# A change to a kernel

A Trainium2 kernel in raw Bass. Each change is traced through the code before it is run; then its result is given, and at the end why.

## The inputs

From the reference program:

~~~python
kernel_name = 'mk_cond_resid_d4_seqx_r4_582bd2'
~~~

The reference program's inputs, by name, type and shape:

~~~text
x: float32 [16, 256, 256]
condB_tauraws: float32 [16]
cond_256: float32 [16, 64]
condB_bn2: float32 [16]
cond_1024: float32 [16, 256]
itok_B_0_2: int32 [16]
fside_Bx8_0: float32 [16, 8]
condB_sharedgateprob: float32 [16]
itok_B_0_7: int32 [16]
L0_cond_tau_ctx: float32 []
L0_cond_Wg: float32 [256, 512]
L0_cond_bg: float32 [256]
L0_cond_Wn1: float32 [64, 256]
L0_cond_bn1: float32 [64]
L0_cond_Wsoma: float32 [256, 256]
L0_cond_bsoma: float32 [256]
L0_cond_Wtemp: float32 [256, 256]
L0_cond_btemp: float32 [256]
L0_cond_Wout: float32 [256, 256]
L0_cond_gamma: float32 [256]
L0_cond_beta: float32 [256]
L1_cond_W1: float32 [256, 64]
L1_cond_b1: float32 [64]
L1_cond_v: float32 [64]
L2_cond_Wg: float32 [8, 256, 1024]
L2_cond_Wu: float32 [8, 256, 1024]
L2_cond_Wd: float32 [8, 1024, 256]
L2_cond_Sg: float32 [256, 1024]
L2_cond_Su: float32 [256, 1024]
L2_cond_Sd: float32 [1024, 256]
L3_cond_W1: float32 [256, 1024]
L3_cond_b1: float32 [1024]
L3_cond_W2: float32 [1024, 192]
L3_cond_b2: float32 [192]
L3_cond_We: float32 [8, 1024, 64]
L3_cond_be: float32 [8, 64]
~~~

## The kernel

This version passes the check below. Parts that the changes do not touch are left out, as marked.

~~~python
from contextlib import ExitStack
import concourse.bass as bass
from concourse import mybir
P = 128
B, S, D = 16, 256, 256
T = B * S
DH = D // P
BB = 2
BT = BB * S
NBLK = T // BT
ND = 16
NE, F = 8, 1024
FC = F // P
# ... lines 14 to 16 left out
LONE = 4
# ... lines 18 to 38 left out
NACC = 4
NEG = -1e30
STEPS, CHUNKS = [], []
for k, (e, blocks) in enumerate(RUNS):
    first = len(CHUNKS) if k >= LONE else k * FC
# ... lines 44 to 73 left out
    return 2.4 if FIRST_USE[STEPS[i][3]] == i else 3.4
ON_PE = {2, 3, 4, 5, 27, 31, 33, 38, 39, 41, 44, 46} | set(range(7, 7 + ND))
def order():
# ... lines 77 to 88 stand in the diff
    rest = []
    lanes = [[(b, s, j) for b in range(NBLK) for j in range(PIECES)] for s in range(BB)]
    had = [0.0, LAG]
    for s, n in ((0, PIECES), (1, ahead)):
# ... lines 93 to 187 left out
    out.append(("late", queue[-1]))
    while queue:
        back()
    return out
# ... lines 192 to 198 stand in the diff
               "max", "top", "xT_lo", "den", "rden", "prob", "probT_lo", "res"])
SIDE_POOL = [f"add{d}" for d in range(1, ND)]
SPLITS = {"x_hi", "ctx_hi", "t_hi", "p_hi", "q_hi", "x_lo", "ctx_lo", "t_lo", "p_lo", "q_lo", "xT_lo", "probT_lo"}
def at(stages, s, b, name):
    plain = [x for x in stages if x not in SPLITS]
    if s == 0 and "soma" in plain:
        plain.remove("soma")
        plain.insert(plain.index("mix1" if "mix1" in plain else "alpha") + 1, "soma")
# ... lines 207 to 218 stand in the diff
    AX = mybir.AxisListType.X
    ctx = ExitStack()
    with ctx:
        def sb(name, shape, dt=fp32):
            return ctx.enter_context(nc.sbuf_tensor(name, shape, dt))
        def sem(name):
            return ctx.enter_context(nc.semaphore(name))
# ... lines 226 to 236 left out
        acc = [sb(f"acc{i}", [P, DH, BT]) for i in range(NACC)]
# ... lines 238 to 242 left out
        ema = [sb(f"ema{s}", [P, DH, S]) for s in range(BB)]
        gated = [sb(f"gated{s}", [P, DH, S]) for s in range(BB)]
# ... lines 245 to 247 left out
        small = [sb(f"small{s}", [P, S]) for s in range(BB)]
        mod_pair = [sb(f"mod_pair{s}", [P, S], f32r) for s in range(BB)]
        stat = [sb(f"stat{s}", [P, S]) for s in range(BB)]
# ... lines 251 to 254 left out
        top = [sb(f"top{s}", [P, 2]) for s in range(BB)]
        den = [sb(f"den{s}", [P, 2]) for s in range(BB)]
        NSPLIT = 10 * D + 2 * A
# ... lines 258 to 265 stand in the diff
                side_hi[:, at_:at_ + halves * width], side_lo[:, at_:at_ + halves * width], plain)]
        wg, wtemp, wsoma, wout, wn1 = (weight(a, n, w) for a, n, w in (
            (0, 4, D), (4 * D, 2, D), (6 * D, 2, D), (8 * D, 2, D), (10 * D, 2, A)))
        wa1_t = sb("wa1", [P, DH, P])
        v128 = sb("v128", [P, vec128.shape[1]])
        bg, bsoma, btemp = v128[:, 0:2], v128[:, 2:4], v128[:, 4:6]
        gamma, beta, b1h, b2a = v128[:, 6:8], v128[:, 8:10], v128[:, 10:18], v128[:, 18:19]
        b2b = v128[:, 19:20]
# ... lines 274 to 280 stand in the diff
        sel = sb("sel", [P, ND], f32r)
        mean_w = sb("mean_w", [P, P], f32r)
        row_sum = sb("row_sum", [P, DH])
        eps = sb("eps", [P, 1])
        junk = sb("junk", [P, 3])
        bl = sb("bl", [P, DH, ND])
        bl_top = sb("bl_top", [P, DH])
        bl_sum = sb("bl_sum", [P, DH])
        tau = sb("tau", [P, ND + 1])
        alpha = sb("alpha", [P, ND + 1])
        typ_i = sb("typ_i", [P, B], i32)
# ... lines 292 to 298 stand in the diff
        ex_i = sb("ex_i", [P, B], i32)
        ex_f = sb("ex_f", [P, 2, B])
        ex_row = sb("ex_row", [P, B], u32)
# ... lines 302 to 321 stand in the diff
        s_hhi, s_hlo, s_down, s_acc = sem("hidden_hi"), sem("hidden_lo"), sem("down"), sem("acc")
        ORDER = order()
        SPLIT_AT = {}
# ... lines 325 to 331 left out
        def f(t):
            return t.bitcast(fp32)
        def su(stages, name):
            return stages.index(name) + 1
        def pe_at(s, b, name):
            return at(SIDE_PE, s, b, name)
        def act_at(s, b, name):
            return at(SIDE_ACT, s, b, name)
        def dve_at(s, b, name):
            return at(SIDE_DVE, s, b, name)
# ... lines 342 to 351 left out
        def _(sp):
# ... lines 353 to 355 left out
            def fetch(n):
# ... lines 357 to 359 left out
                if n >= NRAW:
                    sp.wait_ge(s_wlo, n - NRAW + 1)
                raw = w_raw[n % NRAW]
                if e == HEAD:
                    sp.dma_start(raw[:, 0:HROW], head_chunks[c]).then_inc(s_raw[n % NRAW], 16)
                else:
                    sp.dma_start(raw[:], chunks[e, c]).then_inc(s_raw[n % NRAW], 16)
            def fetch_plain(n):
                if n >= NLONE:
                    return
                if n >= PSLOTS:
# ... lines 371 to 388 stand in the diff
                fetch(n)
            for x in ORDER:
                if x[0] == "side" and x[3] == 0 and x[1] + 1 < NBLK:
                    _, b, s, _ = x
                    if b:
                        sp.wait_ge(l_dve[s], dve_at(s, b - 1, "res"))
# ... lines 395 to 403 left out
            for i in range(NACC):
                sp.wait_ge(s_y[i], 16 * (NBLK // NACC))
        @block.tensor
        def _(pe):
            mm = nc.tensor.matmul
            def plain_sum(out, pairs):
                for i, (w, x) in enumerate(pairs):
                    last = mm(out, w, x, start=i == 0, stop=i == len(pairs) - 1)
                return last
            def exact_sum(out, quads, start=True, stop=True, lone=True):
                for i, (wh, wl, xh, xl) in enumerate(quads):
                    end = stop and i == len(quads) - 1
                    mm(out, wh, xl, start=start and i == 0, stop=False, skip_group_check=not lone)
# ... lines 417 to 424 stand in the diff
                    else:
                        last = exact_sum(both[:, h, :], [(w[0][:, k, c], w[1][:, k, c], *x) for k, x in enumerate(xs)])
                return last
            def side(b, s, j):
                ps, both = ps_side[s], ps_both[s]
                X, sm = x_in[s][b % 2], small[s]
                one = [(X[:, h, :],) if b == 0 else (one_hi[s][:, h, :], one_lo[s][:, h, :]) for h in range(DH)]
                two = [(ema[s][:, h, :],) if b == 0 else (two_hi[s][:, h, :], two_lo[s][:, h, :]) for h in range(DH)]
                tk = [(temporal[s][:, h, :],) if b == 0 else one[h] for h in range(DH)]
                pk = [(trace[s][0][:, h, :],) if b == 0 else two[h] for h in range(DH)]
                lead = b == 0 and s == 0
                if j == 2:
                    if b == 0:
                        pe.wait_ge(s_x[s][0], x_at(0))
                        pe.wait_ge(s_sidew[2], 16)
                        last = plain_sum(ps[0:A, 0:S], [(wn1[2][:, k, :], one[k][0]) for k in range(DH)])
                    else:
                        pe.wait_ge(l_dve[s], dve_at(s, b, "x_lo"))
                        last = exact_sum(ps[0:A, 0:S], [(wn1[0][:, k, :], wn1[1][:, k, :], *one[k]) for k in range(DH)])
                    last.then_inc(l_pe[s], 1)
                elif j == 3:
                    if b == 0:
                        pe.wait_ge(s_sidew[1], 16)
# ... lines 448 to 455 stand in the diff
                    if b == 0:
                        pe.wait_ge(s_sidew[0], 16)
# ... lines 458 to 466 stand in the diff
                        if not lead:
                            pe.wait_ge(l_act[s], act_at(s, b, "alpha"))
                        pe.wait_ge(l_dve[s], dve_at(s, b, "modpair"))
                        if b == 0:
                            pe.wait_ge(su_dve, su(SETUP_DVE, "small"))
                    elif not lead:
                        pe.wait_ge(l_dve[s], dve_at(s, b, f"scan{d - 1}"))
                    elif d > 1:
                        pe.wait_ge(l_dve[s], dve_at(s, b, f"mul{d - 2}"))
                    mm((lead_mix[d % 2] if lead else ps)[:, 0:S], sel[:, d:d + 1].broadcast_to([P, P]), mod_pair[s][:],
                       start=True, stop=True).then_inc(l_pe[s], 1)
                elif j == 27:
                    pe.wait_ge(l_dve[s], dve_at(s, b, f"scan{ND - 1}" if b == 0 else "t_lo"))
                    if b == 0:
                        pe.wait_ge(l_pool[s], pool_at(s, b, f"add{ND - 1}"))
                        pe.wait_ge(l_act[s], act_at(s, b, "soma"))
                    project(both, wtemp, b, tk).then_inc(l_pe[s], 1)
# ... lines 484 to 495 stand in the diff
                    last.then_inc(l_pe[s], 1)
                elif j == 38:
# ... lines 498 to 504 stand in the diff
                    pe.wait_ge(l_act[s], act_at(s, b, "attn"))
                    mm(ps[:, 0:S], v_col.broadcast_to([P, P]), sm[:], start=True, stop=True).then_inc(l_pe[s], 1)
                elif j == 41:
                    pe.wait_ge(l_dve[s], dve_at(s, b, "sc0"))
# ... lines 509 to 512 left out
                    last.then_inc(l_pe[s], 1)
                elif j == 44:
                    pe.wait_ge(l_dve[s], dve_at(s, b, "prob"))
# ... lines 516 to 596 left out
            for x in ORDER:
                if x[0] == "side":
                    side(*x[1:])
                elif x[0] == "front":
                    (front_plain if x[1] < NLONE else front)(x[1])
# ... lines 602 to 614 stand in the diff
                        else:
                            act.wait_ge(su_act, su(SETUP_ACT, "blexp0"))
                        activate(bl[:, h, :], bl[:, h, :], ACT.Exp, bias=bl_top[:, h:h + 1],
                                 accum_out=bl_sum[:, h:h + 1]).then_inc(su_act, 1)
                elif j == "part0":
                    act.wait_ge(s_sidew[0], 16)
                    activate(side_hi[:, 0:4 * D], stage[0], ACT.Copy).then_inc(su_act, 1)
                elif j == "part1":
# ... lines 623 to 629 stand in the diff
                X = x_in[s][b % 2]
                lead = b == 0 and s == 0
                if j == 0 and b:
                    act.wait_ge(s_x[s][b % 2], x_at(b))
                    act.wait_ge(l_pe[s], pe_at(s, b - 1, "pooled"))
                    activate(one_hi[s][:], X[:], ACT.Copy).then_inc(l_act[s], 1)
                elif j == 1 and b:
                    act.wait_ge(l_dve[s], dve_at(s, b, "ctx"))
# ... lines 638 to 644 stand in the diff
                    act.wait_ge(l_pe[s], pe_at(s, b, "soma"))
                    for h in range(DH):
                        last = activate(soma[s][:, h, :], both[:, h, :], ACT.Gelu, bias=bsoma[:, h:h + 1])
                    last.then_inc(l_act[s], 1)
                elif j == 4:
                    if b == 0:
                        act.wait_ge(su_dve, su(SETUP_DVE, "small"))
                    act.wait_ge(l_pe[s], pe_at(s, b, "mod"))
                    activate(stat[s][0:ND, :], ps[0:ND, 0:S], ACT.Tanh, bias=bn2_half[:], scale=0.5).then_inc(l_act[s], 1)
                elif j == 5:
                    act.wait_ge(l_pe[s], pe_at(s, b, "gate"))
                    for h in range(DH):
                        last = activate(gated[s][:, h, :], (lead_gate if lead else both)[:, h, :], ACT.Tanh,
                                        bias=half128[:, h:h + 1], scale=0.5)
# ... lines 659 to 663 left out
                elif j == 25 and b:
                    act.wait_ge(l_pool[s], pool_at(s, b, f"add{ND - 1}"))
                    activate(one_hi[s][:], temporal[s][:], ACT.Copy).then_inc(l_act[s], 1)
                elif j == 27:
                    act.wait_ge(l_pe[s], pe_at(s, b, "tgate"))
                    if b == 0:
                        act.wait_ge(l_pool[s], pool_at(s, b, f"add{ND - 1}"))
                    for h in range(DH):
                        last = activate(trace[s][0][:, h, :], both[:, h, :], ACT.Tanh,
                                        bias=half128[:, 2 + h:3 + h], scale=0.5)
                    last.then_inc(l_act[s], 1)
                elif j == 29 and b:
                    act.wait_ge(l_dve[s], dve_at(s, b, "prod"))
# ... lines 677 to 693 stand in the diff
                    act.wait_ge(l_pe[s], pe_at(s, b, "attn"))
                    activate(small[s][0:A, :], ps[0:A, 0:S], ACT.Tanh, bias=ba1[0:A]).then_inc(l_act[s], 1)
                elif j == 41:
                    act.wait_ge(l_dve[s], dve_at(s, b, "top"))
# ... lines 698 to 704 left out
                    act.wait_ge(l_pe[s], pe_at(s, b, "xT"))
# ... lines 706 to 740 left out
            def front(i):
# ... lines 742 to 748 left out
                if e == HEAD:
                    activate(h[:], ps_gate[i % 2][:], ACT.Gelu, bias=b1h[:, c:c + 1]).then_inc(s_act, 1)
                else:
                    activate(h[:, tok], ps_gate[i % 2][:, tok], ACT.Silu).then_inc(s_act, 1)
            def late(i):
# ... lines 754 to 756 left out
                else:
                    act.wait_ge(s_hid, UPS[i])
                if i >= NLONE + DEPTH:
# ... lines 760 to 770 stand in the diff
                if x[0] == "side":
                    side(*x[1:])
                elif x[0] == "setup":
                    setup(x[1])
# ... lines 775 to 780 left out
                elif x[0] == "late" and x[1] >= NLONE:
                    late(x[1])
        @block.vector
        def _(dve):
            V, TS, TT, STT = nc.vector, nc.vector.tensor_scalar, nc.vector.tensor_tensor, nc.vector.scalar_tensor_tensor
# ... lines 786 to 814 stand in the diff
                    for h in range(DH):
                        last = TS(bl[:, h, :], bl[:, h, :], bl_sum[:, h:h + 1], 0.5, ALU.mult, ALU.mult)
                    last.then_inc(su_dve, 1)
                elif j == "part1":
                    dve.wait_ge(su_act, su(SETUP_ACT, "hi4"))
                    TT(side_lo[:, 4 * D:8 * D], stage[1], f(side_hi[:, 4 * D:8 * D]), ALU.subtract).then_inc(su_dve, 1)
# ... lines 821 to 856 stand in the diff
            def side(b, s, j):
                ps, both = ps_side[s], ps_both[s]
                q = b * BB + s
                X, x1, cen, mod = x_in[s][b % 2], temporal[s], ema[s], stat[s][0:ND, :]
                score, prob = trace[s][0:2]
                lead = b == 0 and s == 0
                def mine(name):
                    dve.wait_ge(l_dve[s], dve_at(s, b, name))
# ... lines 865 to 919 left out
                elif j == 32 and b:
                    dve.wait_ge(l_act[s], act_at(s, b, "q_hi"))
                    TT(one_lo[s][:], gated[s][:], f(one_hi[s][:]), ALU.subtract).then_inc(l_dve[s], 1)
                elif j == 34:
                    dve.wait_ge(l_act[s], act_at(s, b, "std"))
                    V.reciprocal(stat[s][:], stat[s][:]).then_inc(l_dve[s], 1)
                elif j == 35:
                    mine("rstd")
                    TT(cen[:], cen[:], stat[s][:].unsqueeze(1).broadcast_to([P, DH, S]), ALU.mult).then_inc(l_dve[s], 1)
                elif j == 36:
                    mine("norm")
                    for h in range(DH):
                        last = TS(cen[:, h, :], cen[:, h, :], gamma[:, h:h + 1], beta[:, h:h + 1], ALU.mult, ALU.add)
                    last.then_inc(l_dve[s], 1)
# ... lines 934 to 939 stand in the diff
                    mine("sc0")
                    STT(score[:], mask[:, 1], pen[:, 1, q:q + 1], score[:], ALU.mult, ALU.add).then_inc(l_dve[s], 1)
                    mine("sc1")
                    for jh in range(2):
                        diagonal = score[:, jh, jh * P:(jh + 1) * P]
                        last = STT(diagonal, idn[:], pen[:, 2, q:q + 1], diagonal, ALU.mult, ALU.add)
                    last.then_inc(l_dve[s], 1)
                elif j == 40:
                    mine("score")
                    V.tensor_reduce(top[s][:], score[:], AX, ALU.max).then_inc(l_dve[s], 1)
                    mine("max")
                    TS(top[s][:], top[s][:], -1.0, None, ALU.mult).then_inc(l_dve[s], 1)
                elif j == 42:
# ... lines 953 to 957 left out
                    TT(den[s][:], den[s][:], cnt[:, q, :], ALU.mult).then_inc(l_dve[s], 1)
                    mine("den")
                    V.reciprocal(den[s][:], den[s][:]).then_inc(l_dve[s], 1)
# ... lines 961 to 964 left out
                elif j == 45 and b:
                    dve.wait_ge(l_act[s], act_at(s, b, "probT"))
                    TT(two_lo[s][:], both, f(two_hi[s][:]), ALU.subtract).then_inc(l_dve[s], 1)
                elif j == 46:
# ... lines 969 to 976 stand in the diff
                e, b, c = CHUNKS[n]
                k, raw = n % WSLOTS, w_raw[n % NRAW]
                dve.wait_ge(s_whi, n + 1)
                def lo(cols, src):
                    return TT(w_lo[k][:, cols], src, f(w_hi[k][:, cols]), ALU.subtract)
# ... lines 982 to 1006 left out
            def back(i):
# ... lines 1008 to 1010 left out
                X = acc[b % NACC]
# ... lines 1012 to 1023 left out
                else:
                    STT(X[:, 0, :], ps_out[:, 0, :], b2a, X[:, 0, :], ALU.add, ALU.add)
                    for s in range(BB):
                        q, tok = b * BB + s, slice(s * S, (s + 1) * S)
                        last = STT(X[:, 1, tok], ps_out[:, 1, tok], bias_b[:, q:q + 1], X[:, 1, tok], ALU.add, ALU.add)
                last.then_inc(s_acc, 1)
            last_close = {}
            for s in range(BB):
# ... lines 1032 to 1039 stand in the diff
            TS(alpha[:], alpha[:], 1.0, None, ALU.add).then_inc(su_dve, 1)
            done("alpha1")
            V.reciprocal(alpha[:], alpha[:]).then_inc(su_dve, 1)
            for x in ORDER:
# ... lines 1044 to 1050 left out
                    split(*x[1:])
                elif x[0] == "front":
                    front(x[1])
                elif x[0] == "back":
# ... lines 1055 to 1063 stand in the diff
                    i, q = b % 2 * BB + s, b * BB + s
                    nc.gpsimd.indirect_dma_start(
                        out=we_in[i][:], out_offset=None, in_=we_rows[:],
                        in_offset=bass.IndirectOffsetOnAxis(ap=ex_row[:, q:q + 1], axis=0)).then_inc(s_we[i], 16)
            def side(b, s, j):
                if 9 <= j < 8 + ND:
                    d = j - 8
                    pool.wait_ge(l_dve[s], dve_at(s, b, f"scan{d}"))
                    if d > 1:
                        pool.wait_ge(l_pool[s], pool_at(s, b, f"add{d - 1}"))
                    nc.gpsimd.tensor_tensor(temporal[s][:], temporal[s][:], trace[s][d % 3][:],
                                            ALU.add).then_inc(l_pool[s], 1)
            def late(i):
                tok = tokens(STEPS[i][4])
                pool.wait_ge(s_hhi, i - NLONE + 1)
                nc.gpsimd.tensor_tensor(hid_lo[i % DEPTH][:, tok], hid[i % 3][:, tok], f(hid_hi[i % DEPTH][:, tok]),
                                        ALU.subtract).then_inc(s_hlo, 1)
# ... lines 1081 to 1086 stand in the diff
                    late(x[1])
                elif x[0] == "cut" and CHUNKS[x[1]][0] == HEAD and CHUNKS[x[1]][2] == FC - 1:
                    b = CHUNKS[x[1]][1]
                    if b + 2 < NBLK:
                        gather(b + 2)
def kernel(**inputs):
# ... lines 1093 to 1096 left out
    def rows(w):
# ... lines 1098 to 1103 left out
    def tall(w):
        return np.concatenate([w, np.zeros((P - w.shape[0], w.shape[1]), w.dtype)], 0)
    def chunk_rows(gate, up, down):
        first = [w.reshape(DH, P, FC, P).transpose(2, 1, 0, 3).reshape(FC, P, DH * P) for w in (gate, up)]
        return np.concatenate(first + [down.reshape(FC, P, D)], axis=2)
    gs = [chunk_rows(g["L2_cond_Wg"][e], g["L2_cond_Wu"][e], g["L2_cond_Wd"][e]) for e in range(NE)]
    gs.append(chunk_rows(g["L2_cond_Sg"], g["L2_cond_Su"], g["L2_cond_Sd"]))
    w1 = g["L3_cond_W1"].reshape(DH, P, FC, P).transpose(2, 1, 0, 3).reshape(FC, P, DH * P)
    w2 = g["L3_cond_W2"].reshape(FC, P, NSH)
    head = np.concatenate([w1, w2], axis=2)
# ... lines 1114 to 1120 stand in the diff
    b2 = g["L3_cond_b2"]
    b2b = np.zeros((P,), f32)
    b2b[:PART] = b2[P:]
    arrays = {
        "xT": g["x"].reshape(T, D).T,
        "chunks": np.stack(gs),
        "head_chunks": head,
        "sidew": np.concatenate([rows(g["L0_cond_Wg"].T), rows(g["L0_cond_Wtemp"].T), rows(g["L0_cond_Wsoma"].T),
# ... lines 1129 to 1138 stand in the diff
        "be_pad": be_pad,
        "blendT": rows(g["cond_1024"].T).reshape(P, DH, ND),
        "taus": np.concatenate([g["condB_tauraws"], g["L0_cond_tau_ctx"].reshape(1)]),
        "types": g["itok_B_0_2"],
# ... lines 1143 to 1150 stand in the diff
    for name, arr in arrays.items():
        arr = np.ascontiguousarray(arr)
        maps[f"in_{name}"] = arr
        args.append(nc.dram_tensor(f"in_{name}", arr.shape, mybir.dt.from_np(arr.dtype), kind="ExternalInput").ap())
    args.append(nc.dram_tensor("out_yT", (D, T), mybir.dt.float32, kind="ExternalOutput").ap())
# ... lines 1156 to 1158 left out
~~~

## The check

Each version is built for the chip and then run in the instruction-level simulator with its race detector on. The run must end, and the outputs must be finite and agree with the reference within bounds. A version can fail by a data race, a semaphore race, a deadlock, NaN or inf, wrong values, a read of memory that it has not written, or a refusal by the build. The simulator fills memory that was never written with NaN and refuses most reads of bytes that still belong to an earlier tile.

## Change 1, to the kernel above

~~~diff
--- before.py
+++ after.py
@@ -77,12 +77,14 @@
     out = []
     cut = 0
     first = [0, 2, 4, 5, 6, 7, 8, 3] + list(range(9, PIECES))
-    fill = {11: 2, 12: 1, 13: 1, 15: 1, 17: 1, 19: 1, 22: 1, 28: 1, 36: 1, 40: 1, 44: 1}
-    ahead = 0
-    for j in first:
+    fill = {11: 1, 12: 1, 13: 1, 15: 1, 17: 1, 22: 2, 28: 2, 36: 1, 40: 1, 44: 1}
+    ahead = 2
+    out += [("setup", "blend"), ("side", 0, 0, 0), ("side", 0, 0, 2), ("setup", "weights"), ("side", 0, 1, 0),
+            ("setup", "centre"), ("setup", "route")]
+    for j in first[2:]:
         out.append(("side", 0, 0, j))
-        if j in (0, 22, 28, 36):
-            out.append(("setup", {0: "blend", 22: "centre", 28: "route", 36: "bias"}[j]))
+        if j == 36:
+            out.append(("setup", "bias"))
         for _ in range(fill.get(j, 0)):
             out.append(("side", 0, 1, ahead))
             ahead += 1
@@ -192,7 +194,7 @@
 SIDE_PE = (["h1", "soma", "mod", "gate"] + [f"mix{d}" for d in range(ND)]
            + ["tgate", "proj", "var", "attn", "score", "xT", "probT", "pooled"])
 SIDE_ACT = (["x_hi", "ctx_hi", "h1", "soma", "mod", "gate", "alpha",
-             "t_hi", "tgate", "p_hi", "cen", "sq", "q_hi", "std", "attn", "exp", "xT", "probT"])
+             "t_hi", "tgate", "p_hi", "sq", "q_hi", "cen", "std", "attn", "exp", "xT", "probT"])
 SIDE_DVE = (["ctx", "x_lo", "ctx_lo", "mod", "mod_hi", "modpair", "gated"]
             + [f"{what}{d}" for d in range(ND) for what in ("mul", "scan")]
             + ["t_lo", "prod", "p_lo", "q_lo", "rstd", "norm", "affine", "x1", "sc0", "sc1", "score",
@@ -207,12 +209,13 @@
     if b == 0:
         return plain.index(name) + 1
     return len(plain) + (b - 1) * len(stages) + stages.index(name) + 1
-SETUP_DVE = ["memsets", "mean", "alpha1", "alpha", "small", "blmax", "bltop", "blsum", "blend", "row_sum", "row_mean",
-             "centred", "typ", "t0", "t1", "t2", "cnt0", "cnt1", "sg", "ex", "row", "rows", "onehot", "bias",
+SETUP_DVE = ["memsets", "mean", "alpha1", "alpha", "blmax", "bltop", "small", "row_sum", "blsum", "blend", "bias",
              "lo0", "lo4", "lo8"]
+SETUP_POOL = ["row_mean", "centred", "typ", "t0", "t1", "t2", "cnt0", "cnt1", "sg", "ex", "row", "rows",
+              "onehot"]
 SETUP_ACT = ["tau", "blexp0", "blexp1", "hi0", "hi4", "hi8"]
-def residual_stack_kernel(nc, xT, chunks, head_chunks, sidew, vec128, w64, vec16, masks, ident, we_rows,
-                          be_pad, blendT, taus, types, experts, gates, shared_gate, jcount, prow, yT):
+def residual_stack_kernel(nc, xT, chunks, head_chunks, sidew, vec128, w64, masks, ident, we_rows,
+                          be_pad, blendT, taus, types, experts, gates, shared_gate, yT):
     fp32, f32r, bf16 = mybir.dt.float32, mybir.dt.float32r, mybir.dt.bfloat16
     i32, u32 = mybir.dt.int32, mybir.dt.uint32
     ALU, ACT = mybir.AluOpType, mybir.ActivationFunctionType
@@ -258,8 +261,8 @@
         side_hi = sb("side_hi", [P, NSPLIT], f32r)
         side_lo = sb("side_lo", [P, NSPLIT], f32r)
         stage = [acc[i][:].rearrange("p h t -> p (h t)")[:, 0:min(4 * D, NSPLIT - 4 * D * i)] for i in range(3)]
-        mask_raw = acc[3][:].rearrange("p h t -> p (h t)")
         lone_x = acc[3][:, :, 0:S]
+        parts = acc[3][:, 1, S:S + 6 * B].rearrange("p (n b j) -> p n b j", n=3, b=B)
         def weight(at_, halves, width):
             plain = acc[at_ // (4 * D)][:].rearrange("p h t -> p (h t)")[:, at_ % (4 * D):at_ % (4 * D) + halves * width]
             return [t.rearrange("p (k e) -> p k e", k=halves) for t in (
@@ -274,7 +277,7 @@
         half128 = sb("half128", [P, 4])
         c64 = sb("c64", [P, w64.shape[1]])
         wn2, bn1, ba1, v_col = c64[:, 0:P], c64[:, P:P + 1], c64[:, P + 1:P + 2], c64[:, P + 2:P + 3]
-        bn2 = sb("bn2", [ND, 1])
+        sel_src, bn2, jc, row_id = v128[:, 20:20 + ND], v128[0:ND, 36:37], v128[:, 37:42], v128[:, 42:43]
         bn2_half = sb("bn2_half", [ND, 1])
         mask = sb("mask", [P, 2, 2, S], bf16)
         idn = sb("idn", [P, P])
@@ -292,7 +295,6 @@
         typ = sb("typ", [P, 5, B])
         pen = sb("pen", [P, 3, B])
         cnt = sb("cnt", [P, B, 2])
-        jc = sb("jc", [P, 5])
         ge = sb("ge", [P, B, NE])
         sg = sb("sg", [P, 2, B])
         coef = sb("coef", [P, NE + 1, B])
@@ -302,20 +304,19 @@
         onehot = sb("onehot", [NE, B])
         be_sb = hid[2][0:NE, 0:P]
         bias_b = sb("bias_b", [P, B])
-        row_id = sb("row_id", [P, 1])
         bank = [ctx.enter_context(nc.psum_tensor(f"bank{i}", [P, 512], fp32)) for i in range(6)]
         ps_gate, ps_up, ps_side = bank[0:2], bank[2:4], bank[4:6]
         ps_both = [p[:].rearrange("p (h t) -> p h t", h=2) for p in ps_side]
         lead_gate, lead_alpha, lead_mix = ps_up[1][:].rearrange("p (h t) -> p h t", h=2), ps_up[0], ps_gate
         ps_out = ctx.enter_context(nc.psum_tensor("ps_out", [P, DH, BT], fp32))
-        s_tau, s_early, s_late = sem("tau_in"), sem("early_in"), sem("late_in")
+        s_tau, s_bl, s_vec, s_route, s_late = (sem(f"{n}_in") for n in ("tau", "blend", "vectors", "route", "late"))
         s_sidew = [sem(f"sidew_in{i}") for i in range(3)]
         s_raw = [sem(f"raw_in{i}") for i in range(NRAW)]
         s_plain = [sem(f"plain_in{i}") for i in range(PSLOTS)]
         s_x = [[sem(f"x_in{s}_{i}") for i in range(2)] for s in range(BB)]
         s_we = [sem(f"we_in{i}") for i in range(2 * BB)]
         s_y = [sem(f"y_out{i}") for i in range(NACC)]
-        su_dve, su_act, su_pe = sem("setup_dve"), sem("setup_act"), sem("setup_pe")
+        su_dve, su_act, su_pe, su_pool = (sem(f"setup_{n}") for n in ("dve", "act", "pe", "pool"))
         l_pe, l_act, l_dve, l_pool = ([sem(f"lane{s}_{n}") for s in range(BB)] for n in ("pe", "act", "dve", "pool"))
         s_wlo, s_whi, s_rhi, s_rlo = sem("w_lo"), sem("w_hi"), sem("res_hi"), sem("res_lo")
         s_gate, s_up, s_act, s_hid = sem("gate"), sem("up"), sem("activated"), sem("hidden")
@@ -371,18 +372,18 @@
                     sp.wait_ge(s_down, n - PSLOTS + 1)
                 sp.dma_start(plain[n % PSLOTS][:], chunks[n // FC, n % FC]).then_inc(s_plain[n % PSLOTS], 16)
             load_x(0, 0)
-            for i in (2, 0, 1):
+            for i in (2, 0):
                 sp.dma_start(stage[i], sidew[:, 4 * D * i:min(4 * D * (i + 1), NSPLIT)]).then_inc(s_sidew[i], 16)
             load_x(0, 1)
+            sp.dma_start(stage[1], sidew[:, 4 * D:8 * D]).then_inc(s_sidew[1], 16)
+            sp.dma_start(typ_i[:], types.partition_broadcast(P)).then_inc(s_route, 16)
+            sp.dma_start(ge[:], gates.partition_broadcast(P)).then_inc(s_route, 16)
+            sp.dma_start(sg[:, 0, :], shared_gate.partition_broadcast(P)).then_inc(s_route, 16)
+            sp.dma_start(ex_i[:], experts.partition_broadcast(P)).then_inc(s_route, 16)
+            sp.dma_start(be_sb, be_pad[:]).then_inc(s_late, 16)
             sp.dma_start(wa1_t[:].rearrange("p k a -> p (k a)"), sidew[:, NSPLIT:NSPLIT + 2 * P]).then_inc(s_late, 16)
-            sp.dma_start(typ_i[:], types.partition_broadcast(P)).then_inc(s_late, 16)
-            sp.dma_start(jc[:], jcount[:]).then_inc(s_late, 16)
-            sp.dma_start(ge[:], gates.partition_broadcast(P)).then_inc(s_late, 16)
-            sp.dma_start(sg[:, 0, :], shared_gate.partition_broadcast(P)).then_inc(s_late, 16)
-            sp.dma_start(ex_i[:], experts.partition_broadcast(P)).then_inc(s_late, 16)
-            sp.dma_start(row_id[:], prow[:]).then_inc(s_late, 16)
-            sp.dma_start(be_sb, be_pad[:]).then_inc(s_late, 16)
-            sp.dma_start(mask_raw, masks.rearrange("p n j l -> p (n j l)")).then_inc(s_late, 16)
+            sp.dma_start(mask[:].rearrange("p n j l -> p (n j l)"), masks.bitcast(bf16)).then_inc(s_late, 16)
+            sp.dma_start(idn[:], ident[:]).then_inc(s_late, 16)
             for n in range(PSLOTS):
                 fetch_plain(n)
             for n in range(NRAW):
@@ -417,8 +418,8 @@
                     mm(out, wl, xh, start=False, stop=False, skip_group_check=not lone)
                     last = mm(out, wh, xh, start=False, stop=end, skip_group_check=not lone)
                 return last
-            def project(both, w, b, xs):
-                for h in range(DH):
+            def project(both, w, b, xs, halves=range(DH)):
+                for h in halves:
                     c = slice(h * P, (h + 1) * P)
                     if b == 0:
                         last = plain_sum(both[:, h, :], [(w[2][:, k, c], x[0]) for k, x in enumerate(xs)])
@@ -448,8 +449,12 @@
                     pe.wait_ge(l_act[s], act_at(s, b, "mod" if lead else "h1"))
                     project(both, wsoma, b, one).then_inc(l_pe[s], 1)
                 elif j == 4:
-                    if b == 0:
-                        pe.wait_ge(s_early, 80)
+                    if lead:
+                        pe.wait_ge(s_sidew[0], 16)
+                        pe.wait_ge(l_dve[s], dve_at(s, b, "ctx"))
+                        project(lead_gate, wg, b, one + two, [0])
+                    if b == 0:
+                        pe.wait_ge(s_vec, 32)
                     pe.wait_ge(l_act[s], act_at(s, b, "h1" if lead else "soma"))
                     mm(ps[:, 0:S], wn2, sm[:], start=True, stop=True).then_inc(l_pe[s], 1)
                 elif j == 5:
@@ -458,9 +463,12 @@
                         pe.wait_ge(l_dve[s], dve_at(s, b, "ctx"))
                     else:
                         pe.wait_ge(l_dve[s], dve_at(s, b, "ctx_lo"))
-                    if not lead:
+                    if lead:
+                        last = project(lead_gate, wg, b, one + two, [1])
+                    else:
                         pe.wait_ge(l_act[s], act_at(s, b, "mod"))
-                    project(lead_gate if lead else both, wg, b, one + two).then_inc(l_pe[s], 1)
+                        last = project(both, wg, b, one + two)
+                    last.then_inc(l_pe[s], 1)
                 elif 7 <= j < 7 + ND:
                     d = j - 7
                     if d == 0:
@@ -484,12 +492,16 @@
                 elif j == 31:
                     pe.wait_ge(l_dve[s], dve_at(s, b, "prod" if b == 0 else "p_lo"))
                     pe.wait_ge(l_act[s], act_at(s, b, "tgate"))
+                    if b == 0:
+                        pe.wait_ge(su_pool, su(SETUP_POOL, "centred"))
                     project(both, wout, b, pk).then_inc(l_pe[s], 1)
                 elif j == 33:
                     if b == 0:
-                        pe.wait_ge(l_act[s], act_at(s, b, "sq"))
-                        last = plain_sum(ps[:, 0:S], [(f(mean_w[:]), gated[s][:, h, :]) for h in range(DH)])
+                        pe.wait_ge(l_act[s], act_at(s, b, "sq" if lead else "cen"))
+                        last = plain_sum((lead_mix[0] if lead else ps)[:, 0:S],
+                                         [(f(mean_w[:]), gated[s][:, h, :]) for h in range(DH)])
                     else:
+                        pe.wait_ge(l_act[s], act_at(s, b, "cen"))
                         pe.wait_ge(l_dve[s], dve_at(s, b, "q_lo"))
                         last = plain_sum(ps[:, 0:S], [(mean_w[:], t[s][:, h, :]) for t in (one_lo, one_hi)
                                                       for h in range(DH)])
@@ -498,7 +510,7 @@
                     pe.wait_ge(l_dve[s], dve_at(s, b, "x1"))
                     pe.wait_ge(l_act[s], act_at(s, b, "std"))
                     if b == 0:
-                        pe.wait_ge(s_late, 144)
+                        pe.wait_ge(s_late, 64)
                     plain_sum(ps[:, 0:S], [(wa1_t[:, k, :], temporal[s][:, k, :])
                                              for k in range(DH)]).then_inc(l_pe[s], 1)
                 elif j == 39:
@@ -602,13 +614,15 @@
                 elif x[0] == "back":
                     (back_plain if x[1] < NLONE else back)(x[1])
                 elif x == ("setup", "bias"):
-                    pe.wait_ge(su_dve, su(SETUP_DVE, "onehot"))
+                    pe.wait_ge(su_pool, su(SETUP_POOL, "onehot"))
+                    pe.wait_ge(s_late, 64)
                     mm(ps_out[:, 0, 0:B], be_sb, onehot[:], start=True, stop=True).then_inc(su_pe, 1)
         @block.scalar
         def _(act):
             activate = nc.scalar.activation
             def setup(j):
                 if j == "blend":
+                    act.wait_ge(s_bl, 16)
                     for h in range(DH):
                         if h == 0:
                             act.wait_ge(su_dve, su(SETUP_DVE, "bltop"))
@@ -623,7 +637,7 @@
                     act.wait_ge(s_sidew[1], 16)
                     activate(side_hi[:, 4 * D:8 * D], stage[1], ACT.Copy).then_inc(su_act, 1)
                 elif j == "part2":
-                    act.wait_ge(su_dve, su(SETUP_DVE, "centred"))
+                    act.wait_ge(su_pool, su(SETUP_POOL, "centred"))
                     activate(side_hi[:, 8 * D:NSPLIT], stage[2], ACT.Copy).then_inc(su_act, 1)
             def side(b, s, j):
                 ps, both = ps_side[s], ps_both[s]
@@ -638,7 +652,7 @@
                     activate(two_hi[s][:], ema[s][:], ACT.Copy).then_inc(l_act[s], 1)
                 elif j == 2:
                     if b == 0:
-                        act.wait_ge(s_early, 80)
+                        act.wait_ge(s_vec, 32)
                     act.wait_ge(l_pe[s], pe_at(s, b, "h1"))
                     activate(small[s][0:A, :], ps[0:A, 0:S], ACT.Gelu, bias=bn1[0:A]).then_inc(l_act[s], 1)
                 elif j == 3:
@@ -677,17 +691,16 @@
                     activate(two_hi[s][:], trace[s][0][:], ACT.Copy).then_inc(l_act[s], 1)
                 elif j == 31:
                     act.wait_ge(l_pe[s], pe_at(s, b, "proj"))
-                    activate(ema[s][:], both, ACT.Copy, scale=0.5).then_inc(l_act[s], 1)
-                    act.wait_ge(l_act[s], act_at(s, b, "cen"))
-                    activate(gated[s][:], ema[s][:], ACT.Square).then_inc(l_act[s], 1)
+                    activate(gated[s][:], both, ACT.Square, scale=0.5).then_inc(l_act[s], 1)
                     if b:
                         act.wait_ge(l_act[s], act_at(s, b, "sq"))
                         activate(one_hi[s][:], gated[s][:], ACT.Copy).then_inc(l_act[s], 1)
+                    activate(ema[s][:], both, ACT.Copy, scale=0.5).then_inc(l_act[s], 1)
                     if lead:
                         activate(junk[:, 0:1], eps[:], ACT.Sqrt)
                 elif j == 33:
                     act.wait_ge(l_pe[s], pe_at(s, b, "var"))
-                    activate(stat[s][:], ps[:, 0:S], ACT.Sqrt, bias=eps[:]).then_inc(l_act[s], 1)
+                    activate(stat[s][:], (lead_mix[0] if lead else ps)[:, 0:S], ACT.Sqrt, bias=eps[:]).then_inc(l_act[s], 1)
                     if lead:
                         activate(junk[:, 1:2], eps[:], ACT.Tanh)
                 elif j == 38:
@@ -760,11 +773,9 @@
                     act.wait_ge(s_down, i - DEPTH + 1)
                 activate(hid_hi[i % DEPTH][:, tok], hid[i % 3][:, tok], ACT.Copy).then_inc(s_hhi, 1)
             act.dma_start(tau[:], taus.partition_broadcast(P)).then_inc(s_tau, 16)
-            act.dma_start(bl[:], blendT[:]).then_inc(s_early, 16)
-            act.dma_start(c64[:], w64[:]).then_inc(s_early, 16)
-            act.dma_start(v128[:], vec128[:]).then_inc(s_early, 16)
-            act.dma_start(bn2[:], vec16[:]).then_inc(s_early, 16)
-            act.dma_start(idn[:], ident[:]).then_inc(s_early, 16)
+            act.dma_start(bl[:], blendT[:]).then_inc(s_bl, 16)
+            act.dma_start(c64[:], w64[:]).then_inc(s_vec, 16)
+            act.dma_start(v128[:], vec128[:]).then_inc(s_vec, 16)
             act.wait_ge(s_tau, 16)
             activate(alpha[:], tau[:], ACT.Exp).then_inc(su_act, 1)
             for x in ORDER:
@@ -786,29 +797,23 @@
             def done(name):
                 dve.wait_ge(su_dve, su(SETUP_DVE, name))
             def setup(j):
-                if j == "centre":
-                    w = stage[2][:, 0:2 * D].rearrange("p (k e) -> p k e", k=2)
-                    dve.wait_ge(s_sidew[2], 16)
-                    V.tensor_reduce(row_sum[:], w, AX, ALU.add).then_inc(su_dve, 1)
-                    done("row_sum")
-                    TS(row_sum[:], row_sum[:], -1.0 / D, None, ALU.mult).then_inc(su_dve, 1)
-                    done("row_mean")
-                    for k in range(DH):
-                        last = TS(w[:, k, :], w[:, k, :], row_sum[:, k:k + 1], None, ALU.add)
-                    last.then_inc(su_dve, 1)
-                elif j == "part2":
+                if j == "part2":
                     dve.wait_ge(su_act, su(SETUP_ACT, "hi8"))
                     TT(side_lo[:, 8 * D:NSPLIT], stage[2], f(side_hi[:, 8 * D:NSPLIT]), ALU.subtract).then_inc(su_dve, 1)
                 elif j == "blend":
-                    dve.wait_ge(s_early, 80)
-                    TS(half128[:, 0:2], bg, 0.5, None, ALU.mult)
-                    TS(half128[:, 2:4], btemp, 0.5, None, ALU.mult)
-                    TS(bn2_half[:], bn2[:], 0.5, None, ALU.mult)
-                    V.tensor_copy(sel[0:ND, :], idn[0:ND, 0:ND])
-                    V.tensor_copy(sel[32:32 + ND, :], idn[0:ND, 0:ND]).then_inc(su_dve, 1)
+                    dve.wait_ge(s_bl, 16)
                     V.tensor_reduce(bl_top[:], bl[:], AX, ALU.max).then_inc(su_dve, 1)
                     done("blmax")
                     TS(bl_top[:], bl_top[:], -1.0, None, ALU.mult).then_inc(su_dve, 1)
+                elif j == "weights":
+                    dve.wait_ge(s_vec, 32)
+                    TS(half128[:, 0:2], bg, 0.5, None, ALU.mult)
+                    TS(half128[:, 2:4], btemp, 0.5, None, ALU.mult)
+                    TS(bn2_half[:], bn2, 0.5, None, ALU.mult)
+                    V.tensor_copy(sel[:], sel_src).then_inc(su_dve, 1)
+                    dve.wait_ge(s_sidew[2], 16)
+                    V.tensor_reduce(row_sum[:], stage[2][:, 0:2 * D].rearrange("p (k e) -> p k e", k=2), AX,
+                                    ALU.add).then_inc(su_dve, 1)
                     dve.wait_ge(su_act, su(SETUP_ACT, "blexp1"))
                     V.reciprocal(bl_sum[:], bl_sum[:]).then_inc(su_dve, 1)
                     done("blsum")
@@ -821,36 +826,6 @@
                 elif j == "part0":
                     dve.wait_ge(su_act, su(SETUP_ACT, "hi0"))
                     TT(side_lo[:, 0:4 * D], stage[0], f(side_hi[:, 0:4 * D]), ALU.subtract).then_inc(su_dve, 1)
-                elif j == "route":
-                    dve.wait_ge(s_late, 144)
-                    V.tensor_copy(mask[:].rearrange("p n j l -> p (n j l)"), mask_raw)
-                    V.tensor_copy(typ[:, 0, :], typ_i[:]).then_inc(su_dve, 1)
-                    done("typ")
-                    TS(typ[:, 1, :], typ[:, 0, :], 0.0, None, ALU.is_equal).then_inc(su_dve, 1)
-                    TS(typ[:, 2, :], typ[:, 0, :], 1.0, None, ALU.is_equal).then_inc(su_dve, 1)
-                    done("t1")
-                    TT(typ[:, 4, :], typ[:, 1, :], typ[:, 2, :], ALU.add).then_inc(su_dve, 1)
-                    done("t2")
-                    TS(typ[:, 3, :], typ[:, 4, :], -1.0, 1.0, ALU.mult, ALU.add).then_inc(su_dve, 1)
-                    done("cnt0")
-                    TS(pen[:], typ[:, 1:4, :], NEG, None, ALU.mult)
-                    for jh in range(2):
-                        TS(cnt[:, :, jh], typ[:, 1, :], jc[:, jh:jh + 1], None, ALU.mult)
-                    V.tensor_copy(ex_f[:, 0, :], ex_i[:]).then_inc(su_dve, 1)
-                    done("cnt1")
-                    for jh in range(2):
-                        STT(cnt[:, :, jh], typ[:, 2, :], jc[:, 2 + jh:3 + jh], cnt[:, :, jh], ALU.mult, ALU.add)
-                    TS(sg[:, 1, :], sg[:, 0, :], -1.0, 1.0, ALU.mult, ALU.add).then_inc(su_dve, 1)
-                    done("sg")
-                    for jh in range(2):
-                        STT(cnt[:, :, jh], typ[:, 3, :], jc[:, 4:5], cnt[:, :, jh], ALU.mult, ALU.add)
-                    for e in range(NE):
-                        TT(coef[:, e, :], ge[:, :, e], sg[:, 1, :], ALU.mult)
-                    V.tensor_copy(coef[:, NE, :], sg[:, 0, :]).then_inc(su_dve, 1)
-                    TS(ex_f[:, 1, :], ex_f[:, 0, :], float(P), row_id[:], ALU.mult, ALU.add).then_inc(su_dve, 1)
-                    done("row")
-                    V.tensor_copy(ex_row[:], ex_f[:, 1, :]).then_inc(su_dve, 1)
-                    TS(onehot[:], ex_f[0:NE, 0, :], row_id[0:NE, :], None, ALU.is_equal).then_inc(su_dve, 1)
                 elif j == "bias":
                     dve.wait_ge(su_pe, 1)
                     TS(bias_b[:], ps_out[:, 0, 0:B], b2b, None, ALU.add).then_inc(su_dve, 1)
@@ -934,6 +909,9 @@
                     mine("affine")
                     TT(x1[:], cen[:], X[:], ALU.add).then_inc(l_dve[s], 1)
                 elif j == 39:
+                    if b == 0:
+                        dve.wait_ge(su_pool, su(SETUP_POOL, "onehot"))
+                        dve.wait_ge(s_late, 64)
                     dve.wait_ge(l_pe[s], pe_at(s, b, "score"))
                     STT(score[:], mask[:, 0], pen[:, 0, q:q + 1],
                         ps[:, 0:S].unsqueeze(1).broadcast_to([P, 2, S]), ALU.mult, ALU.add).then_inc(l_dve[s], 1)
@@ -969,8 +947,8 @@
                     dve.wait_ge(l_pe[s], pe_at(s, b, "pooled"))
                     if b >= NACC:
                         dve.wait_ge(s_y[b % NACC], 16 * (b // NACC))
-                    if b == 0:
-                        done("lo0" if s else "rows")
+                    if b == 0 and s:
+                        done("lo0")
                     TT(lone_x if lead else acc[b % NACC][:, :, s * S:(s + 1) * S], both, x1[:],
                        ALU.add).then_inc(l_dve[s], 1)
             def cut(n):
@@ -1032,8 +1010,7 @@
                 V.memset(f(mod_pair[s][:]), 0.0)
                 V.memset(small[s][:], 0.0)
             V.memset(eps[:], 1e-5)
-            V.memset(stat[0][:, 0:P], 1.0 / D)
-            V.memset(f(sel[:]), 0.0).then_inc(su_dve, 1)
+            V.memset(stat[0][:, 0:P], 1.0 / D).then_inc(su_dve, 1)
             done("memsets")
             V.tensor_copy(mean_w[:], stat[0][:, 0:P]).then_inc(su_dve, 1)
             dve.wait_ge(su_act, su(SETUP_ACT, "tau"))
@@ -1055,9 +1032,52 @@
                     back(x[1])
         @block.gpsimd
         def _(pool):
+            G, TT, TS, STT = (nc.gpsimd, nc.gpsimd.tensor_tensor, nc.gpsimd.tensor_scalar,
+                              nc.gpsimd.scalar_tensor_tensor)
+            def done(name):
+                pool.wait_ge(su_pool, su(SETUP_POOL, name))
+            def setup(j):
+                if j == "centre":
+                    w = stage[2][:, 0:2 * D].rearrange("p (k e) -> p k e", k=2)
+                    pool.wait_ge(su_dve, su(SETUP_DVE, "row_sum"))
+                    TS(row_sum[:], row_sum[:], -1.0 / D, None, ALU.mult).then_inc(su_pool, 1)
+                    done("row_mean")
+                    for k in range(DH):
+                        last = TS(w[:, k, :], w[:, k, :], row_sum[:, k:k + 1], None, ALU.add)
+                    last.then_inc(su_pool, 1)
+                elif j == "route":
+                    pool.wait_ge(s_route, 64)
+                    pool.wait_ge(s_vec, 32)
+                    G.tensor_copy(typ[:, 0, :], typ_i[:]).then_inc(su_pool, 1)
+                    done("typ")
+                    TS(typ[:, 1, :], typ[:, 0, :], 0.0, None, ALU.is_equal).then_inc(su_pool, 1)
+                    TS(typ[:, 2, :], typ[:, 0, :], 1.0, None, ALU.is_equal).then_inc(su_pool, 1)
+                    done("t1")
+                    TT(typ[:, 4, :], typ[:, 1, :], typ[:, 2, :], ALU.add).then_inc(su_pool, 1)
+                    done("t2")
+                    TS(typ[:, 3, :], typ[:, 4, :], -1.0, 1.0, ALU.mult, ALU.add).then_inc(su_pool, 1)
+                    done("cnt0")
+                    TS(pen[:], typ[:, 1:4, :], NEG, None, ALU.mult)
+                    for jh in range(2):
+                        TS(parts[:, 0, :, jh], typ[:, 1, :], jc[:, jh:jh + 1], None, ALU.mult)
+                        TS(parts[:, 1, :, jh], typ[:, 2, :], jc[:, 2 + jh:3 + jh], None, ALU.mult)
+                        TS(parts[:, 2, :, jh], typ[:, 3, :], jc[:, 4:5], None, ALU.mult)
+                    G.tensor_copy(ex_f[:, 0, :], ex_i[:]).then_inc(su_pool, 1)
+                    done("cnt1")
+                    TT(cnt[:], parts[:, 0], parts[:, 1], ALU.add)
+                    TS(sg[:, 1, :], sg[:, 0, :], -1.0, 1.0, ALU.mult, ALU.add).then_inc(su_pool, 1)
+                    done("sg")
+                    TT(cnt[:], cnt[:], parts[:, 2], ALU.add)
+                    for e in range(NE):
+                        TT(coef[:, e, :], ge[:, :, e], sg[:, 1, :], ALU.mult)
+                    G.tensor_copy(coef[:, NE, :], sg[:, 0, :]).then_inc(su_pool, 1)
+                    TS(ex_f[:, 1, :], ex_f[:, 0, :], float(P), row_id, ALU.mult, ALU.add).then_inc(su_pool, 1)
+                    done("row")
+                    G.tensor_copy(ex_row[:], ex_f[:, 1, :]).then_inc(su_pool, 1)
+                    TS(onehot[:], ex_f[0:NE, 0, :], row_id[0:NE, :], None, ALU.is_equal).then_inc(su_pool, 1)
             def gather(b):
                 if b < 2:
-                    pool.wait_ge(su_dve, su(SETUP_DVE, "rows"))
+                    done("rows")
                 else:
                     pool.wait_ge(s_wlo, HEAD_CUT[b - 2] + 1)
                 for s in range(BB):
@@ -1081,6 +1101,8 @@
             for x in ORDER:
                 if x[0] == "side":
                     side(*x[1:])
+                elif x[0] == "setup":
+                    setup(x[1])
                 elif x[0] == "gather":
                     gather(x[1])
                 elif x[0] == "late" and x[1] >= NLONE:
@@ -1114,7 +1136,9 @@
     f32 = np.float32
     j = np.arange(S).reshape(2, P).T
     key = np.arange(S)
-    masks = np.stack([key > j[:, :, None], key < j[:, :, None]], 1).astype(f32)
+    masks = np.stack([key > j[:, :, None], key < j[:, :, None]], 1).reshape(P, -1).astype(np.uint16) * 0x3F80
+    picks = np.zeros((P, ND), f32)
+    picks[:ND] = picks[32:32 + ND] = np.eye(ND)
     jcount = np.concatenate([j + 1, S - j, np.full((P, 1), S - 1)], 1).astype(f32)
     be_pad = np.zeros((NE, P), f32)
     be_pad[:, PART:] = g["L3_cond_be"]
@@ -1129,10 +1153,10 @@
                                  rows(g["L0_cond_Wout"].T), rows(g["L0_cond_Wn1"].T), rows(wide(g["L1_cond_W1"]))], 1),
         "vec128": np.concatenate([cols(g[n]) for n in ("L0_cond_bg", "L0_cond_bsoma", "L0_cond_btemp",
                                                        "L0_cond_gamma", "L0_cond_beta", "L3_cond_b1")]
-                                 + [b2[:P, None], b2b[:, None]], 1),
+                                 + [b2[:P, None], b2b[:, None], picks, tall(g["condB_bn2"][:, None]), jcount,
+                                    np.arange(P, dtype=f32)[:, None]], 1),
         "w64": np.concatenate([tall(wide(g["cond_256"].T)), tall(g["L0_cond_bn1"][:, None]),
                                tall(g["L1_cond_b1"][:, None]), tall(g["L1_cond_v"][:, None])], 1),
-        "vec16": g["condB_bn2"][:, None],
         "masks": masks,
         "ident": np.eye(P, dtype=f32),
         "we_rows": g["L3_cond_We"].reshape(NE, FC, P, PART).transpose(0, 2, 1, 3).reshape(NE * P, FC * PART),
@@ -1143,8 +1167,6 @@
         "experts": g["itok_B_0_7"],
         "gates": g["fside_Bx8_0"],
         "shared_gate": g["condB_sharedgateprob"],
-        "jcount": jcount,
-        "prow": np.arange(P, dtype=f32)[:, None],
     }
     nc = bacc.Bacc("TRN2", target_bir_lowering=False, num_devices=1)
     maps, args = {}, []
~~~

### Trace

1. Hunks in order.
 - Order: seven head entries are fixed, `fill` is redistributed, and `ahead` starts at 2.
 - Stage lists: ACT puts `cen` after `q_hi`; `SETUP_DVE` is cut; `SETUP_POOL` is new.
 - Kernel arguments lose `vec16`, `jcount` and `prow`.
 - `mask_raw` gives way to `parts` in `acc[3]`.
 - `bn2`, `jc`, `row_id` and `sel_src` become slices of `v128`.
 - Semaphores: `s_early` splits into `s_bl`, `s_vec`; `s_route` and `su_pool` are added.
 - SP DMAs are reordered; mask and `idn` load directly.
 - PE: `project` takes halves; lead gate half 0 moves to j=4; j=31 waits on the pool; var for lead goes to `lead_mix[0]`.
 - ACT: Square reads PSUM directly and `cen` follows.
 - DVE: `centre` and `route` leave, `weights` arrives, j=39 gains two waits, j=46 loses one, and the `sel` memset goes.
 - Pool: centre and route arrive.
 - Host: masks, `vec128` and the dict change.

2. Argument order. The dict reads xT, chunks, head_chunks, sidew, vec128, w64, masks, ident, we_rows, be_pad, blendT, taus, types, experts, gates, shared_gate, then yT. The new signature reads the same. `vec128` columns: 2+2+2+2+2+8 = 18, b2 at 18, b2b at 19, picks 20 to 35, bn2 at 36, jcount (2+2+1) 37 to 41, row number at 42. The slices `20:20 + ND`, `36:37`, `37:42`, `42:43` match.

3. Does the mask survive as bits? `.astype(np.uint16) * 0x3F80` gives 0 or 0x3F80, which is bf16 1.0. Its shape is (P, 1024), against `mask` of 2·2·256 = 1024 per partition, in the order n, j, l. Both DMA sides are bf16, so SP performs no cast; a cast would have required GpSimd.

4. Semaphore totals. `s_vec`: c64 and v128, 32. `s_bl`: 16. `s_route`: typ_i, ge, sg, ex_i, 64. `s_late`: be_sb, wa1, mask, idn, 64. Every shared wait asks for the full total, so no partial sum can satisfy it early.

5. DVE counts. memsets 1, mean 2, alpha1 3, alpha 4; setup blend gives blmax 5, bltop 6; weights gives small 7, row_sum 8, blsum 9, blend 10; then bias 11 and the three lo entries. The printed increments occur in that order. ACT's exponentials wait for bltop (6), and DVE's `blexp1` wait comes after 8; ACT handles `("setup", "blend")` as its first ORDER entry. No cycle there.

6. Pool counts. row_mean 1, centred 2, typ 3, t0 4, t1 5, t2 6, cnt0 7, cnt1 8, sg 9, ex 10, row 11, rows 12, onehot 13. Each printed `then_inc` falls on its name. Dependent pairs: typ4 follows `done("t1")`, typ3 follows `done("t2")`, pen and parts follow `done("cnt0")`. The sum of parts 0 and 1 follows `done("cnt1")`, which is on the later copy. The Trainium skill's GPSIMD page warns that consecutive Pool instructions do not synchronise cores; here each producer and consumer stays on the same partitions and also has a wait. Each core goes through its instructions in order, so all eight finishing the copy covers the parts before it. `coef` reads `sg[:, 1]` after `done("sg")`. `onehot` reads `ex_f[:, 0]`, covered by cnt1.

7. Are the Pool operands legal? All are SBUF: row_sum, stage[2], typ, v128 slices, parts. No PSUM operand appears. `STT` is only bound and never called on the pool. Tensor-scalar with a `[P,1]` pointer of fp32 keeps the earlier forms.

8. `parts` occupies h=1, columns 256 to 351 of `acc[3]`: 3·16·2 = 96. `lone_x` is columns 0 to 255 of both h, so the bytes are disjoint. This is why the lead's `done("rows")` at j=46 may go. Block 3 writes those columns later on DVE, after j=39 of block 0 waited for onehot (13), itself after parts were consumed. Closed by `dve.wait_ge(su_pool, su(SETUP_POOL, "onehot"))`.

9. Centre. DVE reduces `stage[2][:, 0:512]` after `s_sidew[2]`; the pool waits for row_sum before writing it. PE's wn1 read at j=2 uses the columns after 2D, so there is no overlap. PE wout at j=31 waits for `centred` for both lanes, and ACT part2 waits for it too; DVE part2 follows hi8.

10. `sel` now needs no memset because `sel_src` fills all 128 partitions, identity at 0–15 and 32–47 and zeros elsewhere. PE waits `small` at d=0. `bn2_half` and `half128` are also complete at `small`, which ACT waits for at j=4.

11. ACT's `small[s][0:A]` write against the DVE memset: ACT has passed bltop (6 > memsets 1) before side j=2. `bn1` arrives under `s_vec` 32.

12. Lane order. `first[2:]` starts at 4, since 0 and 2 are emitted by hand. Lane 1 emits 0, and `ahead` = 2 skips piece 1; lane 0's list also lacks 1, and ACT's branch says `j == 1 and b`. The fill total is 12, so `ahead` ends at 14: j=11 gives 2, 12 gives 3, 13 gives 4, 15 gives 5, 17 gives 6, 22 gives 7 and 8, 28 gives 9 and 10, then 11, 12, 13. The use of `ahead` below counts off that many from lane 1, so nothing is repeated. Lane pieces remain ascending. PE at j=8 in lane 1 needs scan0, which needs mix0 at j=7: acyclic.

13. Lead gate split. Half 0 writes `ps_up[1]` columns 0–255 with start and stop; after the mod matmul, half 1 does columns 256–511. The second start clears bits over the bank but not data, and half 0 has finished accumulating. ACT reads only after `gate`. The j=4 half waits for `s_sidew[0]` and `ctx`; x was waited for at j=2.

14. Square and cen. `Square` with scale 0.5 equals the square of the halved value. b > 0 increments sq, q_hi, cen, as listed; b = 0 drops q_hi through `SPLITS`, leaving sq, cen. Does PE var overwrite `ps` while ACT still reads it for cen? Lane 1 and every b > 0 wait for `cen`. The lead waits only for `sq`, but writes `lead_mix[0]`, another bank, so no bank collision. DVE's `norm` reads ema after rstd, which waits `std`, later than cen on ACT.

15. `lead_mix[0]` is `ps_gate[0]`. Mix14 was consumed before proj (prod follows the scans). Could a front overwrite var before ACT's Sqrt? The first loop contains no front, and PE passes j=38, which waits for `std`, before any later entry.

16. Moved late data. PE j=38 and bias wait `s_late` 64; DVE j=39 waits it before mask and idn, and onehot before pen. PE transposes with idn follow j=38. Pool gather now uses its own `done("rows")`; the printed entries put route first. Readers of coef and the PE transposes sit partly in left-out lines; DVE's own are behind j=39. SBUF grows by about 64 bytes.

17. Weighing. No printed access lacks an order, no count disagrees, and no cycle was found. The riskiest new access is the lead's var in `ps_gate[0]` beside ACT's cen read of `ps_side[0]`; it closes by `(lead_mix[0] if lead else ps)` and by the `std` wait at j=38. Residual doubt lies in left-out readers and Pool operand rules. The forecast is a pass.

Verdict before the run: it passes the check (chance of passing: 80 in 100).

### Result

The version passed the check. It also gave the right result on a Trainium2 chip.

## Why change 1 passed

A near version failed with a data race:

~~~text
PsumBankConflict: PSUM bank conflict (core 0): PE WRITE(bank4) and the earlier Activation READ(bank4) both use PSUM bank 4, partitions 0-31, and nothing orders them: the earlier instruction is Activation instruction #25 and engine PE is only synchronized with Activation instructions through #24.
Prior Instruction I-16739 : ACT Activation out=[dt.float32@ema0_set:[[512, 128], [1, 512]]] in=[dt.float32@bank4_set:[[512, 128], [1, 512]], 0, 0.5, 0] func=ActivationFunctionType.Copy  update:S[lane0_act]++1
[cut]
~~~

From that version to this one:

~~~diff
--- before.py
+++ after.py
@@ -498,7 +498,9 @@
                 elif j == 33:
                     if b == 0:
-                        pe.wait_ge(l_act[s], act_at(s, b, "sq"))
-                        last = plain_sum(ps[:, 0:S], [(f(mean_w[:]), gated[s][:, h, :]) for h in range(DH)])
+                        pe.wait_ge(l_act[s], act_at(s, b, "sq" if lead else "cen"))
+                        last = plain_sum((lead_mix[0] if lead else ps)[:, 0:S],
+                                         [(f(mean_w[:]), gated[s][:, h, :]) for h in range(DH)])
                     else:
+                        pe.wait_ge(l_act[s], act_at(s, b, "cen"))
                         pe.wait_ge(l_dve[s], dve_at(s, b, "q_lo"))
                         last = plain_sum(ps[:, 0:S], [(mean_w[:], t[s][:, h, :]) for t in (one_lo, one_hi)
@@ -699,5 +701,5 @@
                 elif j == 33:
                     act.wait_ge(l_pe[s], pe_at(s, b, "var"))
-                    activate(stat[s][:], ps[:, 0:S], ACT.Sqrt, bias=eps[:]).then_inc(l_act[s], 1)
+                    activate(stat[s][:], (lead_mix[0] if lead else ps)[:, 0:S], ACT.Sqrt, bias=eps[:]).then_inc(l_act[s], 1)
                     if lead:
                         activate(junk[:, 1:2], eps[:], ACT.Tanh)
~~~

The change makes ACT square straight out of PSUM (`activate(gated[s][:], both, ACT.Square, scale=0.5)`) and moves the `cen` copy behind it, so `both` in `ps_side[s]` is still being read after `sq` has counted.

In block 0 of the near version PE waited only for `sq` (in later blocks only for DVE's `q_lo`, which does not wait for `cen` either) and then wrote the variance into `ps`, the same bank. The message shows it: PE writes bank4, which is `ps_side[0]`, while ACT's Copy with scale 0.5 into `ema0` (#25) reads it, and PE is synchronized only through #24, likely the Square. The block is not named; likely it is the lead, `b == 0`, lane 0.

Here the lead writes `(lead_mix[0] if lead else ps)`, which is `ps_gate[0]`, and ACT's Sqrt reads the same place. Lane 1 of block 0, and both lanes of later blocks, wait for `cen`. PE's next write to `ps_side[0]` in the lead's lane, j=38, waits for `std`, which ACT counts after `cen`.

The rule comes from the message and from the Trainium skill's PSUM page: two engines on one bank and quadrant must be ordered, whatever the addresses. The message checks order; the page adds that the chip does not arbitrate.

The trace in hindsight. Steps 14 and 15 decided it: they found the `cen` read beside the variance write, the other bank for the lead, the `cen` wait elsewhere, and the `std` wait at j=38. The near version confirms that risk.

Step 12 has a slip: "Lane pieces remain ascending" holds for lane 1 (0, then 2 to 13) but not lane 0, where `first` gives 4, 5, 6, 7, 8, 3, 9. The order of lane 0 was the same before the change, and the verdict does not rest on it.

Steps 12 and 16 lean partly on left-out lines, for the use of `ahead` and the readers of `coef` and `idn`. The pass settles that doubt for the simulator, and the chip run gave the right result.

To carry over. When a second read of a PSUM bank is moved behind the step whose semaphore released that bank, check that the next writer of the bank waits for the later read or goes to another bank, in every lane and block branch.
